# A change to a kernel

A Trainium2 kernel in Tile for eight cores. Each change is traced through the code before it is run; then its result is given, and at the end why.

## The inputs

From the reference program:

~~~python
kernel_name = 'mk_decoder_postln_d1_seqx_r2_c605c0'
~~~

The reference program's inputs, by name, type and shape, before any split over the cores:

~~~text
x: bfloat16 [8, 512, 512]
ctx_1024: bfloat16 [8, 120, 512]
L0_attn_Wq: bfloat16 [512, 512]
L0_attn_Wk: bfloat16 [512, 512]
L0_attn_Wv: bfloat16 [512, 512]
L0_attn_Wo: bfloat16 [512, 512]
L0_attn_bo: bfloat16 [512]
L0_xattn_Wq: bfloat16 [512, 512]
L0_xattn_bq: bfloat16 [512]
L0_xattn_Wk: bfloat16 [512, 512]
L0_xattn_bk: bfloat16 [512]
L0_xattn_Wv: bfloat16 [512, 512]
L0_xattn_bv: bfloat16 [512]
L0_xattn_Wo: bfloat16 [512, 512]
L0_xattn_bo: bfloat16 [512]
L0_ffn_Wq: bfloat16 [512, 512]
L0_ffn_keys: bfloat16 [4, 128, 2, 64]
L0_ffn_down_embed: bfloat16 [8192, 512]
L0_ffn_up_embed: bfloat16 [8192, 512]
L0_ffn_Wg: bfloat16 [2048, 512]
L0_ffn_Wu: bfloat16 [2048, 512]
L0_ffn_Wd: bfloat16 [512, 2048]
~~~

## The kernel

This version passes the check below.

~~~python
import numpy as np
import ml_dtypes
import concourse.bass as bass
import concourse.tile as tile
from concourse import mybir
BF = mybir.dt.bfloat16
F32 = mybir.dt.float32
U32 = mybir.dt.uint32
ACT = mybir.ActivationFunctionType
ALU = mybir.AluOpType
AX = mybir.AxisListType
N_CORES = 8
EPS = 1e-5
NG = 16
PLAN = [((0, 18), (18, 44), (66, 30), (62, 40)), ((8, 37), (45, 50), (105, 30), (106, 40)),
        ((35, 45), (85, 50), (145, 30), (150, 38)), ((75, 50), (130, 50), (180, 20), (190, 38))]
def input_shard_spec():
    cores = ("core_a", "core_b", "hbm")
    spec = {"x": (cores, None, None), "ctx_1024": (cores, None, None), "L0_ffn_Wd": (None, cores)}
    for n in ("L0_attn_Wq", "L0_attn_Wk", "L0_attn_Wv", "L0_attn_Wo", "L0_xattn_Wq", "L0_xattn_Wk", "L0_xattn_Wv",
              "L0_xattn_Wo", "L0_ffn_Wq", "L0_ffn_Wg", "L0_ffn_Wu"):
        spec[n] = (cores, None) if n in ("L0_ffn_Wg", "L0_ffn_Wu") else (("core_a", "core_b"), "hbm")
    return spec
def _consts():
    bf = ml_dtypes.bfloat16
    p = np.arange(128)
    ident = np.eye(128, dtype=np.float32)
    rotT = np.zeros((128, 128), np.float32)
    for j in range(64):
        rotT[2 * j + 1, 2 * j] = -1.0
        rotT[2 * j, 2 * j + 1] = 1.0
    sel = np.zeros((128, 4, 128), np.float32)
    for g in range(4):
        for c in range(4):
            sel[32 * g + c, c, :] = 1.0
    keep = np.where(p[None, :] >= p[:, None], 3.0e38, 0.0).astype(np.float32)
    inv = 1.0 / 10000.0 ** (np.arange(0, 32, 2, dtype=np.float32) / 32.0)
    ang = np.arange(512, dtype=np.float32)[None, :] * inv[(p % 32) // 2][:, None]
    cs = np.cos(ang).astype(np.float32)
    sn = np.sin(ang).astype(np.float32)
    mneg = np.where(p[:, None] >= p[None, :], 0.0, -320000.0).astype(np.float32)
    io8 = np.tile(np.arange(8, dtype=np.float32)[None, :], (128, 1))
    ident4 = np.repeat(ident, 4, axis=1)
    cb = np.concatenate([ident, rotT, sel.reshape(128, 512), keep, cs, mneg, ident4], axis=1).astype(bf)
    cf = np.concatenate([sn, io8], axis=1).astype(np.float32)
    return cb, cf
def kernel(tc: tile.TileContext, ins: dict, outs: list) -> None:
    nc = tc.nc
    V, S, G, T = nc.vector, nc.scalar, nc.gpsimd, nc.tensor
    out = outs[0]
    x_d = ins["x"][0]
    ctx_d = ins["ctx_1024"][0]
    cb_np, cf_np = _consts()
    cb_d = nc.inline_tensor(cb_np, "const_b")
    cf_d = nc.inline_tensor(cf_np, "const_f")
    from contextlib import ExitStack
    es = ExitStack()
    with es:
        const = es.enter_context(tc.sbuf_pool(name="const", bufs=1))
        wpool = es.enter_context(tc.sbuf_pool(name="w", bufs=1))
        work = es.enter_context(tc.sbuf_pool(name="work", bufs=2))
        ps_s = es.enter_context(tc.psum_pool(name="ps_s", bufs=3))
        ps_c = es.enter_context(tc.psum_pool(name="ps_c", bufs=2))
        ps_m = es.enter_context(tc.psum_pool(name="ps_m", bufs=2))
        ps_y = es.enter_context(tc.psum_pool(name="ps_y", bufs=1))
        dram = es.enter_context(tc.tile_pool(name="dram", bufs=1, space=bass.MemoryType.DRAM))
        table = dram.tile([8192, 1024], BF, name="table")
        stage_cm = tc.sbuf_pool(name="stage", bufs=1)
        stage = stage_cm.__enter__()
        GROUP = [list(range(8))]
        cb = const.tile([128, 2048], BF, name="cb")
        nc.sync.dma_start(out=cb[:], in_=cb_d[:, :])
        n1 = stage.tile([128, 4, 256], BF, name="n3", bufs=2)
        for a, wn in enumerate(("L0_attn_Wq", "L0_attn_Wk", "L0_attn_Wv", "L0_attn_Wo")):
            (nc.sync if a % 2 == 0 else nc.scalar).dma_start(out=n1[:, a, :], in_=ins[wn][:, :])
        x_b = const.tile([128, 4, 512], BF, name="x_b")
        nc.sync.dma_start(out=x_b[:], in_=x_d.rearrange("(c p) d -> p c d", p=128))
        cf = const.tile([128, 520], F32, name="cf")
        nc.scalar.dma_start(out=cf[:], in_=cf_d[:, :])
        ident = cb[:, 0:128]
        rotT = cb[:, 128:256]
        sel = cb[:, 256:768].rearrange("p (c n) -> p c n", c=4)
        keep = cb[:, 768:896]
        cosT = cb[:, 896:1408]
        sinT = cf[:, 0:512]
        mneg = cb[:, 1408:1536]
        ident4 = cb[:, 1536:2048].rearrange("p (m k) -> p m k", k=4)
        io8 = cf[:, 512:520]
        evac_n = [0]
        def evac(dst, src, scale=None):
            evac_n[0] += 1
            if scale is not None:
                S.activation(dst, src, ACT.Copy, scale=scale)
            elif evac_n[0] % 2:
                S.copy(dst, src)
            else:
                V.tensor_copy(dst, src)
        def gather_all(dst, src):
            with tc.collective(replica_groups=GROUP, shared_outs=[dst], sems=1) as cc:
                (recv,) = cc.sems
                cc.remote_dma_broadcast_einops(dst, src, remote_sem=recv, repeat="R p f -> S p R f")
                cc.wait_inc(recv, 16, acquire=[dst])
        def transpose_into(dst, srcs):
            n = srcs[0].shape[0]
            pt = ps_m.tile([128, 4, 128], BF, name="mm")
            for k, src in enumerate(srcs):
                T.transpose(pt[:, k, 0:n], src, ident[0:n, 0:n])
            return pt[:, 0:len(srcs), 0:n]
        m1 = stage.tile([128, 8, 128], BF, name="m1")
        for a in range(2):
            evac(m1[:, 4 * a:4 * a + 4], transpose_into(None, [n1[:, 2 * a + b, k * 128:(k + 1) * 128] for b in range(2) for k in range(2)]))
        E1 = wpool.tile([128, 8, 1024], BF, name="E1")
        gather_all(E1[:], m1[:].rearrange("p j o -> p (j o)"))
        E1v = E1[:].rearrange("p (c h) (w k o) -> p w h k c o", h=2, w=4, k=2)
        def lhs_w(E, w, c, k):
            return E[:, w, k // 2, k % 2, c, :]
        def rhs_w(E, w, k):
            return E[:, w, k // 2, k % 2]
        xT = stage.tile([128, 4, 512], BF, name="xT")
        for c in range(4):
            evac(xT[:, c, :], transpose_into(None, [x_b[:, t, c * 128:(c + 1) * 128] for t in range(4)]).rearrange("p a b -> p (a b)"))
        n2 = stage.tile([128, 5, 256], BF, name="n2")
        for a, wn in enumerate(("L0_xattn_Wk", "L0_xattn_Wv", "L0_xattn_Wq", "L0_xattn_Wo", "L0_ffn_Wq")):
            nc.sync.dma_start(out=n2[:, a, :], in_=ins[wn][:, :])
        m2 = stage.tile([128, 10, 128], BF, name="m2")
        for js in ((0, 1, 2, 3), (4, 5, 6, 7), (8, 9)):
            evac(m2[:, js[0]:js[-1] + 1, :], transpose_into(None, [n2[:, j // 2, (j % 2) * 128:(j % 2 + 1) * 128] for j in js]))
        E2 = wpool.tile([128, 8, 1280], BF, name="E2")
        gather_all(E2[:], m2[:].rearrange("p j o -> p (j o)"))
        E2v = E2[:].rearrange("p (c h) (w k o) -> p w h k c o", h=2, w=5, k=2)
        m3 = stage.tile([128, 3072], BF, name="m3")
        for j, wn in enumerate(("L0_ffn_Wg", "L0_ffn_Wu")):
            n3 = stage.tile([128, 2, 512], BF, name="n3", bufs=2)
            nc.scalar.dma_start(out=n3[:], in_=ins[wn].rearrange("(h p) i -> p h i", p=128))
            for h in range(2):
                dst = m3[:, j * 1024:(j + 1) * 1024].rearrange("p (k h o) -> p h k o", k=4, h=2)[:, h]
                evac(dst, transpose_into(None, [n3[:, h, k * 128:(k + 1) * 128] for k in range(4)]))
        n4 = stage.tile([128, 4, 256], BF, name="n3", bufs=2)
        nc.scalar.dma_start(out=n4[:], in_=ins["L0_ffn_Wd"].rearrange("(c p) f -> p c f", p=128))
        for h in range(2):
            evac(m3[:, 2048 + h * 512:2048 + (h + 1) * 512].rearrange("p (c d) -> p c d", c=4),
                 transpose_into(None, [n4[:, c, h * 128:(h + 1) * 128] for c in range(4)]), 0.5)
        E3 = wpool.tile([128, 8, 3072], BF, name="E3")
        gather_all(E3[:], m3[:])
        pid = nc.sync.partition_id()
        tview = table[:, :].rearrange("(r p a j) d -> a p r (j d)", r=8, p=128, a=4)
        for a in range(4):
            tt = stage.tile([128, 2, 1024], BF, name="tt")
            for j, wn in enumerate(("L0_ffn_down_embed", "L0_ffn_up_embed")):
                src = ins[wn][bass.ds(pid * 1024, 1024), :].rearrange("(p a j) d -> a p j d", p=128, a=4)[a]
                nc.sync.dma_start(out=tt[:, :, j * 512:(j + 1) * 512], in_=src)
            gather_all(tview[a], tt[:].rearrange("p j d -> p (j d)"))
        brow = const.tile([128, 512], BF, name="brow")
        for g, wn in enumerate(("L0_attn_bo", "L0_xattn_bo", "L0_xattn_bv", "L0_xattn_bq")):
            nc.scalar.dma_start(out=brow[32 * g:32 * g + 1, :], in_=ins[wn][:].unsqueeze(0))
        def ones(g, n=128):
            return sel[32 * g:32 * g + 1, 0, 0:n]
        bk = const.tile([128, 4], BF, name="bk")
        with nc.allow_non_contiguous_dma("small bias"):
            nc.scalar.dma_start(out=bk[:], in_=ins["L0_xattn_bk"][:].rearrange("(c p) -> p c", p=128))
        SC2 = float(32 ** -0.5)
        kT = const.tile([128, 4, 512], BF, name="kT")
        qT_all = const.tile([128, 4, 512], BF, name="qT_all")
        v_a = const.tile([128, 4, 16, 33], BF, name="v_a")
        G.memset(v_a[:], 1.0)
        m_bufs = []
        for n in range(2):
            mb = const.tile([128, 128], BF, name="m_sb%d" % n)
            G.memset(mb[:], 0.0)
            m_bufs.append(mb)
        def rsqrt(dst, var):
            ve = work.tile([128, 1], F32, name="ve")
            V.tensor_scalar(ve[:], var, EPS, None, ALU.add)
            yi = work.tile([128, 1], U32, name="yi")
            V.tensor_scalar(yi[:], ve[:].bitcast(U32), -0.5, 1597463007.0, ALU.mult, ALU.add)
            cur = yi[:].bitcast(F32)
            a = work.tile([128, 1], F32, name="nra")
            b = work.tile([128, 1], F32, name="nrb")
            for n in range(2):
                V.scalar_tensor_tensor(a[:], cur, ve[:], cur, ALU.mult, ALU.mult)
                V.tensor_scalar(b[:], a[:], -0.5, 1.5, ALU.mult, ALU.add)
                if n < 1:
                    nx = work.tile([128, 1], F32, name="nrc")
                    V.tensor_tensor(nx[:], cur, b[:], ALU.mult)
                    cur = nx[:]
                else:
                    V.tensor_tensor(dst, cur, b[:], ALU.mult)
        def layernorm_stats(y):
            st = work.tile([128, 6], F32, name="st")
            V.bn_stats(st[:], y)
            ag = work.tile([128, 2], F32, name="ag")
            V.bn_aggr(ag[:], st[:])
            rs = work.tile([128, 1], F32, name="rs")
            rsqrt(rs[:], ag[:, 1:2])
            nm = work.tile([128, 1], F32, name="nm")
            V.scalar_tensor_tensor(nm[:], ag[:, 0:1], -1.0, rs[:], ALU.mult, ALU.mult)
            return ag, rs, nm
        def attention(i, qT, keys, vals, nkt, kp, masked_tile):
            self_attn = kp == 128
            ps, pn = (ps_m, "mm") if self_attn else (ps_c, "C")
            m_sb = m_bufs[0 if self_attn else 1]
            m_v = m_sb[:].rearrange("p (g c) -> p g c", g=4)
            if self_attn:
                nk = nkt * 128
                for c in range(4):
                    for gp2 in range(2):
                        sp = [ps_s.tile([128, 512], F32, name="S") for j in range(2)]
                        for j in range(2):
                            g = gp2 * 2 + j
                            T.matmul(sp[j][:, 0:nk], lhsT=qT[32 * g:32 * g + 32, c, :],
                                     rhs=keys[32 * g:32 * g + 32, c, 0:nk], start=True, stop=False)
                        for j in range(2):
                            T.matmul(sp[j][:, nk - 128:nk], lhsT=ident, rhs=mneg, start=False, stop=True)
                        for j in range(2):
                            V.tensor_reduce(m_v[:, 2 * gp2 + j, c:c + 1], sp[j][:, 0:nk], AX.X, ALU.max, negate=True)
                        yield
            else:
                for gp2 in range(2):
                    sp = [ps_c.tile([128, 512], F32, name="C") for j in range(2)]
                    sv = [s[:].rearrange("p (c k) -> p c k", c=4)[:, :, 0:kp] for s in sp]
                    for c in range(4):
                        for j in range(2):
                            g = gp2 * 2 + j
                            T.matmul(sv[j][:, c, :], lhsT=qT[32 * g:32 * g + 32, c, :],
                                     rhs=keys[32 * g:32 * g + 32, c, 0:kp], start=(c == 0 or not masked_tile), stop=not masked_tile)
                    if masked_tile:
                        for j in range(2):
                            T.matmul(sv[j], lhsT=ident, rhs=mneg[:, 0:kp].unsqueeze(1).to_broadcast([128, 4, kp]),
                                     start=False, stop=True)
                    for j in range(2):
                        V.tensor_reduce(m_v[:, 2 * gp2 + j, 0:4], sv[j], AX.X, ALU.max, negate=True)
                    yield
            mp = ps.tile([128, 4, 128], BF, name=pn)
            T.transpose(mp[:, 0, :], m_sb[:], ident)
            mT = work.tile([128, 128], BF, name="mT")
            V.tensor_copy(mT[:], mp[:, 0, :])
            o_sb = work.tile([128, 512], BF, name="o_sb")
            yield
            def normalize(ov, h0):
                rc = work.tile([128, 8], F32, name="rc")
                V.reciprocal(rc[:], ov[:, :, 32])
                V.tensor_tensor(o_sb[:, h0 * 32:h0 * 32 + 256].rearrange("p (h e) -> p h e", h=8), ov[:, :, 0:32],
                                rc[:].unsqueeze(2).to_broadcast([128, 8, 32]), ALU.mult)
            if self_attn:
                for c in range(4):
                    Pt = work.tile([128, 2048], BF, name="P")
                    P = Pt[:, 0:4 * nk].rearrange("p (g k q) -> p g k q", g=4, k=nkt)
                    for gp2 in range(2):
                        sp = [ps_s.tile([128, 512], F32, name="S") for j in range(2)]
                        for kt in range(nkt):
                            for j in range(2):
                                g = gp2 * 2 + j
                                r = slice(32 * g, 32 * g + 32)
                                T.matmul(sp[j][:, kt * 128:(kt + 1) * 128], lhsT=keys[r, c, kt * 128:(kt + 1) * 128],
                                         rhs=qT[r, c, :], start=(kt == 0), stop=False)
                        for kt in range(nkt):
                            for j in range(2):
                                g = gp2 * 2 + j
                                r = slice(32 * g, 32 * g + 32)
                                T.matmul(sp[j][:, kt * 128:(kt + 1) * 128], lhsT=sel[r, c, :],
                                         rhs=mT[r, :], start=False, stop=(kt == nkt - 1))
                        for j in range(2):
                            S.activation(P[:, 2 * gp2 + j].rearrange("p k q -> p (k q)"), sp[j][:, 0:nk], ACT.Exp, scale=1.0 / 32.0)
                        yield
                    pm = P[:, :, nkt - 1, :]
                    V.tensor_tensor(pm, pm, keep.unsqueeze(1).to_broadcast([128, 4, 128]), ALU.min)
                    if c % 2 == 0:
                        o = ps_m.tile([128, 512], F32, name="mm")
                        ov = o[:, 0:264].rearrange("p (h e) -> p h e", h=8)
                    for g in range(4):
                        for kt in range(nkt):
                            T.matmul(ov[:, (c % 2) * 4 + g, :], lhsT=P[:, g, kt, :], rhs=vals[:, kt, 4 * c + g, :],
                                     start=(kt == 0), stop=(kt == nkt - 1))
                    if c % 2 == 1:
                        normalize(ov, 8 * (c // 2))
                        yield
            else:
                Pt = work.tile([128, 2048], BF, name="P2", bufs=1)
                P = Pt[0:kp].rearrange("p (h q) -> p h q", h=16)
                for gp2 in range(2):
                    sp = [ps_c.tile([128, 512], F32, name="C") for j in range(2)]
                    for c in range(4):
                        for j in range(2):
                            g = gp2 * 2 + j
                            r = slice(32 * g, 32 * g + 32)
                            T.matmul(sp[j][0:kp, c * 128:(c + 1) * 128], lhsT=keys[r, c, 0:kp], rhs=qT[r, c, :],
                                     start=(c == 0), stop=False)
                    for c in range(4):
                        for j in range(2):
                            g = gp2 * 2 + j
                            r = slice(32 * g, 32 * g + 32)
                            T.matmul(sp[j][0:kp, c * 128:(c + 1) * 128], lhsT=sel[r, c, 0:kp], rhs=mT[r, :],
                                     start=False, stop=(c == 3))
                    pd = P.rearrange("p (c g) q -> p g c q", g=4)
                    for j in range(2):
                        S.activation(pd[:, 2 * gp2 + j], sp[j][0:kp, :].rearrange("p (c q) -> p c q", c=4), ACT.Exp, scale=SC2)
                    yield
                if masked_tile:
                    V.tensor_tensor(P, P, keep[0:kp, :].unsqueeze(1).to_broadcast([kp, 16, 128]), ALU.min)
                for hf in range(2):
                    o = ps_c.tile([128, 512], F32, name="C")
                    ov = o[:, 0:264].rearrange("p (h e) -> p h e", h=8)
                    for hh in range(8):
                        T.matmul(ov[:, hh, :], lhsT=P[:, hf * 8 + hh, :], rhs=vals[0:kp, 0, hf * 8 + hh, :],
                                 start=True, stop=True)
                    normalize(ov, 8 * hf)
                yield
            return transpose4(o_sb[:], "oT", ps, pn)
        def transpose4(src, name, ps, pn):
            pt = ps.tile([128, 4, 128], BF, name=pn)
            for c in range(4):
                T.transpose(pt[:, c, :], src[:, c * 128:(c + 1) * 128], ident)
            dst = work.tile([128, 4, 128], BF, name=name, bufs={"hT": 3, "oT": 2}.get(name, 1))
            S.copy(dst[:], pt[:])
            return dst
        ctx_b = stage.tile([128, 512], BF, name="ctx_b")
        nc.sync.dma_start(out=ctx_b[0:120, :], in_=ctx_d)
        k2T = const.tile([128, 4, 120], BF, name="k2T")
        v2 = const.tile([128, 1, 16, 33], BF, name="v2")
        G.memset(v2[:], 1.0)
        kn = stage.tile([128, 2, 4, 64], BF, name="kn")
        for p in range(2):
            nc.sync.dma_start(out=kn[:, p], in_=ins["L0_ffn_keys"][:, :, p, :].rearrange("h k n -> k h n"))
        keysT = const.tile([128, 2, 2, 128], BF, name="keysT")
        def prep_cross():
            ctxT = stage.tile([128, 4, 120], BF, name="ctxT")
            V.tensor_copy(ctxT[:], transpose_into(None, [ctx_b[0:120, c * 128:(c + 1) * 128] for c in range(4)]))
            pk = ps_m.tile([128, 512], F32, name="mm")
            pkv = pk[:].rearrange("p (c k) -> p c k", c=4)
            for c in range(4):
                for i in range(4):
                    T.matmul(pkv[:, c, 0:120], lhsT=lhs_w(E2v, 0, c, i), rhs=ctxT[:, i, :],
                             start=(i == 0), stop=(i == 3))
            V.tensor_tensor(k2T[:], pkv[:, :, 0:120], bk[:].unsqueeze(2).to_broadcast([128, 4, 120]), ALU.add)
            pv = ps_m.tile([128, 512], F32, name="mm")
            for i in range(4):
                T.matmul(pv[0:120, :], lhsT=ctxT[:, i, :], rhs=rhs_w(E2v, 1, i), start=(i == 0), stop=False)
            T.matmul(pv[0:120, :], lhsT=ones(2, 120), rhs=brow[64:65, :], start=False, stop=True)
            S.copy(v2[0:120, 0, :, 0:32], pv[0:120, :].rearrange("p (h e) -> p h e", h=16))
        def prep_route():
            V.tensor_copy(keysT[:].rearrange("p a b k -> p (a b) k"), transpose_into(None, [
                kn[:, p, 2 * hh:2 * hh + 2, :].rearrange("k r n -> k (r n)") for p in range(2) for hh in range(2)]))
        def qkv():
            for c in range(4):
                for w, dst in ((0, qT_all), (1, kT)):
                    pq = ps_m.tile([128, 512], F32, name="mm")
                    for k in range(4):
                        T.matmul(pq[:], lhsT=lhs_w(E1v, w, c, k), rhs=xT[:, k, :], start=(k == 0), stop=(k == 3))
                    qb = stage.tile([128, 512], BF, name="qb", bufs=2)
                    S.copy(qb[:], pq[:])
                    pr = ps_m.tile([128, 512], F32, name="mm")
                    T.matmul(pr[:], lhsT=rotT, rhs=qb[:], start=True, stop=True)
                    t1 = stage.tile([128, 512], BF, name="t1", bufs=2)
                    t2 = stage.tile([128, 512], BF, name="t2", bufs=2)
                    V.tensor_tensor(t1[:], qb[:], cosT, ALU.mult)
                    V.tensor_tensor(t2[:], pr[:], sinT, ALU.mult)
                    V.tensor_tensor(dst[:, c, :], t1[:], t2[:], ALU.add)
            for i in range(4):
                pv = ps_m.tile([128, 512], F32, name="mm")
                for k in range(4):
                    T.matmul(pv[:], lhsT=xT[:, k, i * 128:(i + 1) * 128], rhs=rhs_w(E1v, 2, k), start=(k == 0), stop=(k == 3))
                S.copy(v_a[:, i, :, 0:32], pv[:].rearrange("p (h e) -> p h e", h=16))
        def out_proj_ln(oT, WT, g, resid_b, resid, nm_):
            ps, pn = (ps_m, "mm") if nm_ == "x1" else (ps_c, "C")
            py = ps.tile([128, 512], F32, name=pn)
            T.matmul(py[:], lhsT=ones(g), rhs=brow[32 * g:32 * g + 1, :], start=True, stop=False)
            if resid_b is not None:
                T.matmul(py[:], lhsT=ident, rhs=resid_b, start=False, stop=False)
            for c in range(4):
                T.matmul(py[:], lhsT=oT[:, c, :], rhs=WT(c), start=False, stop=(c == 3))
            if resid is not None:
                y = work.tile([128, 512], F32, name="y", bufs=1)
                V.tensor_tensor(y[:], py[:], resid[:], ALU.add)
            else:
                y = py
            yield
            ag, rs, nm = layernorm_stats(y[:])
            xnb = work.tile([128, 512], BF, name=nm_ + "b", bufs=3 if nm_ == "x2" else 2)
            S.activation(xnb[:], y[:], ACT.Identity, bias=nm[:], scale=rs[:])
            xn = work.tile([128, 512], F32, name=nm_, bufs=1 if nm_ == "x2" else 2)
            if nm_ == "x2":
                V.tensor_scalar(xn[:], y[:], ag[:, 0:1], rs[:], ALU.subtract, ALU.mult)
            else:
                S.activation(xn[:], y[:], ACT.Identity, bias=nm[:], scale=rs[:])
            yield
            return xn, xnb
        def self_block(i):
            oT = yield from attention(i, qT_all[:, :, i * 128:(i + 1) * 128], kT, v_a, i + 1, 128, True)
            yield
            st[i]["x1"] = yield from out_proj_ln(oT, lambda c: rhs_w(E1v, 3, c), 0, x_b[:, i, :], None, "x1")
        def cross_block(i):
            x1, x1b = st[i]["x1"]
            x1T = transpose4(x1b[:], "x1T", ps_c, "C")
            yield
            pq = ps_c.tile([128, 512], F32, name="C")
            for c in range(4):
                for k in range(4):
                    T.matmul(pq[:, c * 128:(c + 1) * 128], lhsT=lhs_w(E2v, 2, c, k),
                             rhs=x1T[:, k, :], start=(c == 0 and k == 0), stop=False)
            for c in range(4):
                T.matmul(pq[:, c * 128:(c + 1) * 128], lhsT=brow[96:97, c * 128:(c + 1) * 128], rhs=ones(3), start=False, stop=(c == 3))
            q2 = work.tile([128, 4, 128], BF, name="q2", bufs=1)
            S.copy(q2[:], pq[:].rearrange("p (c t) -> p c t", c=4))
            yield
            oT = yield from attention(i, q2, k2T, v2, 1, 120, i == 0)
            yield
            st[i]["x2"] = yield from out_proj_ln(oT, lambda c: rhs_w(E2v, 3, c), 1, None, x1, "x2")
        def route(i):
            x2, x2b = st[i]["x2"]
            x2lo = work.tile([128, 512], BF, name="x2lo", bufs=3)
            V.tensor_tensor(x2lo[:], x2[:], x2b[:], ALU.subtract)
            hT = transpose4(x2b[:], "hT", ps_c, "C")
            lT = transpose4(x2lo[:], "lT", ps_c, "C")
            st[i]["hT"] = hT
            yield
            pq = ps_c.tile([128, 512], F32, name="C")
            for c in range(4):
                for k in range(4):
                    for n, src in ((0, hT), (1, lT)):
                        T.matmul(pq[:, c * 128:(c + 1) * 128], lhsT=lhs_w(E2v, 4, c, k),
                                 rhs=src[:, k, :], start=(k == 0 and n == 0), stop=(k == 3 and n == 1))
            qh = work.tile([128, 512], BF, name="qh", bufs=1)
            S.copy(qh[:], pq[:])
            ql = work.tile([128, 512], BF, name="ql", bufs=1)
            V.tensor_tensor(ql[:], pq[:], qh[:], ALU.subtract)
            yield
            sm = [ps_c.tile([128, 512], F32, name="C") for r in range(2)]
            for p in range(2):
                for hh in range(2):
                    c = 2 * p + hh
                    for n, q in ((0, qh), (1, ql)):
                        for r in range(2):
                            rr = slice(64 * r, 64 * r + 64)
                            T.matmul(sm[r][:, c * 128:(c + 1) * 128], lhsT=q[rr, c * 128:(c + 1) * 128],
                                     rhs=keysT[rr, p, hh, :], start=(n == 0), stop=(n == 1))
            sv = work.tile([128, 2, 4, 8], F32, name="sv")
            si = work.tile([128, 2, 4, 8], U32, name="si")
            for p in range(2):
                for h in range(4):
                    hh, r = h // 2, h % 2
                    src = sm[r][:, (2 * p + hh) * 128:(2 * p + hh + 1) * 128]
                    V.max(sv[:, p, h, :], src)
                    V.max_index(si[:, p, h, :], sv[:, p, h, :], src)
                yield
            yield
            alls = work.tile([128, 4, 8, 8], F32, name="alls", bufs=1)
            V.tensor_tensor(alls[:], sv[:, 0].unsqueeze(3).to_broadcast([128, 4, 8, 8]),
                            sv[:, 1].unsqueeze(2).to_broadcast([128, 4, 8, 8]), ALU.add)
            ts = work.tile([128, 4, 8], F32, name="ts")
            tp = work.tile([128, 4, 8], U32, name="tp")
            for h in range(4):
                a = alls[:, h].rearrange("p a b -> p (a b)")
                V.max(ts[:, h, :], a)
                V.max_index(tp[:, h, :], ts[:, h, :], a)
            yield
            eq = work.tile([128, 32, 8], F32, name="eq", bufs=1)
            cc = [None, None]
            for n in range(2):
                pi = work.tile([128, 32], U32, name="pi%d" % n)
                if n == 0:
                    V.tensor_scalar(pi[:], tp[:].rearrange("p a b -> p (a b)"), 3, None, ALU.logical_shift_right)
                else:
                    V.tensor_scalar(pi[:], tp[:].rearrange("p a b -> p (a b)"), 7, None, ALU.bitwise_and)
                V.tensor_tensor(eq[:], pi[:].unsqueeze(2).to_broadcast([128, 32, 8]),
                                io8.unsqueeze(1).to_broadcast([128, 32, 8]), ALU.is_equal)
                V.tensor_tensor(eq[:].rearrange("p (h k) i -> p h k i", h=4), eq[:].rearrange("p (h k) i -> p h k i", h=4),
                                si[:, n].unsqueeze(2).to_broadcast([128, 4, 8, 8]), ALU.mult)
                ci = work.tile([128, 32], F32, name="ci%d" % n)
                V.tensor_reduce(ci[:], eq[:], AX.X, ALU.add)
                cc[n] = ci
            ef = work.tile([128, 32], F32, name="ef")
            V.scalar_tensor_tensor(ef[:], cc[0][:], 128.0, cc[1][:], ALU.mult, ALU.add)
            ei = work.tile([128, 32], U32, name="ei")
            V.tensor_scalar(ei[:], ef[:], 8191.0, None, ALU.min)
            d = work.tile([128, 4, 8], F32, name="d")
            V.tensor_tensor(d[:], ts[:], ts[:, :, 0:1].to_broadcast([128, 4, 8]), ALU.subtract)
            S.activation(d[:], d[:], ACT.Exp)
            dn = work.tile([128, 4], F32, name="dn")
            V.tensor_reduce(dn[:], d[:], AX.X, ALU.add)
            V.reciprocal(dn[:], dn[:])
            pw = work.tile([128, 4, 8], F32, name="pw")
            V.scalar_tensor_tensor(pw[:], d[:], 0.5, dn[:].unsqueeze(2).to_broadcast([128, 4, 8]), ALU.mult, ALU.mult)
            st[i]["r"] = (x2b, ei, pw, x2lo)
            yield
        def experts(i):
            x2b, ei, pw, x2lo = st[i]["r"]
            y = ps_y.tile([128, 512], F32, name="Y")
            T.matmul(y[:], lhsT=ident, rhs=x2b[:], start=True, stop=False)
            T.matmul(y[:], lhsT=ident, rhs=x2lo[:], start=False, stop=False)
            w = work.tile([128, 32], F32, name="wdot")
            cf_ = work.tile([128, 32], BF, name="coef")
            pwf = pw[:].rearrange("p h k -> p (h k)")
            for h in range(8):
                if h == 6:
                    act = st[i]["act"]
                    for f in range(16):
                        T.matmul(y[:], lhsT=act[:, f, :], rhs=E3[:, f // 2, 2048 + (f % 2) * 512:2048 + (f % 2) * 512 + 512],
                                 start=False, stop=False)
                rows = []
                for k in range(4):
                    s = h * 4 + k
                    gt = gp.tile([128, 1024], BF, name="gt")
                    off = bass.IndirectOffsetOnAxis(ap=ei[:, s:s + 1], axis=0)
                    G.indirect_dma_start(out=gt[:], out_offset=None, in_=table[:, :], in_offset=off)
                    rows.append(gt)
                    junk = work.tile([128, 512], BF, name="junk", bufs=4)
                    V.tensor_tensor(junk[:], gt[:, 0:512], x2b[:], ALU.mult)
                    S.activation(junk[:], junk[:], ACT.Copy, accum_out=w[:, s:s + 1])
                hs = slice(h * 4, h * 4 + 4)
                t8 = work.tile([128, 4], F32, name="t8")
                S.activation(t8[:], w[:, hs], ACT.Tanh, scale=0.5)
                V.scalar_tensor_tensor(t8[:], t8[:], 1.0, w[:, hs], ALU.add, ALU.mult)
                V.tensor_tensor(cf_[:, hs], t8[:], pwf[:, hs], ALU.mult)
                dg = work.tile([128, 128, 4], BF, name="dg", bufs=2)
                V.tensor_tensor(dg[:], ident4, cf_[:, hs].unsqueeze(1).to_broadcast([128, 128, 4]), ALU.mult)
                for k in range(4):
                    T.matmul(y[:], lhsT=dg[:, :, k], rhs=rows[k][:, 512:1024], start=False, stop=(h == 7 and k == 3))
                yield
            st[i]["y"] = y
        def mlp(i):
            hT = st[i]["hT"]
            act = work.tile([128, 16, 128], BF, name="act", bufs=1)
            for fb in range(4):
                gu = [ps_s.tile([128, 512], F32, name="S") for j in range(2)]
                for j in range(2):
                    for f in range(4):
                        ff = fb * 4 + f
                        for k in range(4):
                            T.matmul(gu[j][:, f * 128:(f + 1) * 128], lhsT=E3[:, ff // 2, j * 1024 + k * 256 + (ff % 2) * 128:j * 1024 + k * 256 + (ff % 2) * 128 + 128],
                                     rhs=hT[:, k, :], start=(k == 0), stop=(k == 3))
                th = work.tile([128, 512], F32, name="th", bufs=1)
                S.activation(th[:], gu[0][:], ACT.Tanh, scale=0.5)
                V.scalar_tensor_tensor(th[:], th[:], 1.0, gu[0][:], ALU.add, ALU.mult)
                V.tensor_tensor(act[:, fb * 4:fb * 4 + 4, :].rearrange("p f t -> p (f t)"), th[:], gu[1][:], ALU.mult)
                yield
            st[i]["act"] = act
        def finish(i):
            y = st[i]["y"]
            ag, rs, nm = layernorm_stats(y[:])
            mine = work.tile([128, 512], BF, name="mine")
            S.activation(mine[:], y[:], ACT.Identity, bias=nm[:], scale=rs[:])
            every = dram.tile([128, 8, 512], BF, name="every%d" % i)
            with tc.collective(replica_groups=[list(range(8))], shared_outs=[every[:]], sems=1) as cc:
                (recv,) = cc.sems
                cc.remote_dma_broadcast_einops(every[:], mine[:], remote_sem=recv, repeat="R p f -> S p R f")
                cc.wait_inc(recv, 16, acquire=[every[:]])
            nc.sync.dma_start(out=out[:, i * 128:(i + 1) * 128, :].rearrange("r p d -> p r d"), in_=every[:])
        st = [{} for _ in range(4)]
        def seq(*gens):
            for g in gens:
                yield from g
        def merge(streams):
            live = [[r, g, t, d / n] for r, g, t, d, n in streams]
            while live:
                cur = min((e for e in live if e[0]()), key=lambda e: e[2])
                try:
                    next(cur[1])
                    cur[2] += cur[3]
                except StopIteration:
                    live.remove(cur)
        def lazy(fn, i):
            yield from fn(i)
        qkv()
        prep_cross()
        prep_route()
        stage_cm.__exit__(None, None, None)
        gp = es.enter_context(tc.sbuf_pool(name="gath", bufs=NG, reuse_waits="tile"))
        def has(i, key):
            return lambda: key in st[i]
        def ex_fin(i):
            yield from experts(i)
            finish(i)
        streams = []
        for i in range(4):
            (a, b), (c, d), (e, f), (g, h) = PLAN[i]
            streams.append((lambda: True, self_block(i), a, b, 22))
            streams.append((has(i, "x1"), seq(lazy(cross_block, i), lazy(route, i)), c, d, 18))
            streams.append((has(i, "hT"), mlp(i), e, f, 4))
            streams.append((lambda i=i: "r" in st[i] and "act" in st[i] and (i == 0 or "y" in st[i - 1]), ex_fin(i), g, h, 8))
        merge(streams)
~~~

## The check

Each version is built for the chip and then run in the instruction-level simulator with its race detector on. The run must end, and the outputs must be finite and agree with the reference within bounds. A version can fail by a data race, a semaphore race, a deadlock, NaN or inf, wrong values, a read of memory that it has not written, or a refusal by the build. The simulator fills memory that was never written with NaN and refuses most reads of bytes that still belong to an earlier tile. Tile gives a tile its slot at its first write; tiles of one tag take their slots in the order in which the code first writes them, while other ready work may be reordered; a deadlock over slots is found when the kernel is built.

## Change 1, to the kernel above

~~~diff
--- before.py
+++ after.py
@@ -149,7 +149,7 @@
             for j, wn in enumerate(("L0_ffn_down_embed", "L0_ffn_up_embed")):
                 src = ins[wn][bass.ds(pid * 1024, 1024), :].rearrange("(p a j) d -> a p j d", p=128, a=4)[a]
                 nc.sync.dma_start(out=tt[:, :, j * 512:(j + 1) * 512], in_=src)
-            gather_all(tview[a], tt[:].rearrange("p j d -> p (j d)"))
+            nc.sync.dma_start(out=table[a*128:(a+1)*128, :], in_=tt[:, 0, :])
         brow = const.tile([128, 512], BF, name="brow")
         for g, wn in enumerate(("L0_attn_bo", "L0_xattn_bo", "L0_xattn_bv", "L0_xattn_bq")):
             nc.scalar.dma_start(out=brow[32 * g:32 * g + 1, :], in_=ins[wn][:].unsqueeze(0))
@@ -501,7 +501,8 @@
                     s = h * 4 + k
                     gt = gp.tile([128, 1024], BF, name="gt")
                     off = bass.IndirectOffsetOnAxis(ap=ei[:, s:s + 1], axis=0)
-                    G.indirect_dma_start(out=gt[:], out_offset=None, in_=table[:, :], in_offset=off)
+                    G.indirect_dma_start(out=gt[:, 0:512], out_offset=None, in_=ins["L0_ffn_down_embed"][:, :], in_offset=off)
+                    G.indirect_dma_start(out=gt[:, 512:1024], out_offset=None, in_=ins["L0_ffn_up_embed"][:, :], in_offset=off)
                     rows.append(gt)
                     junk = work.tile([128, 512], BF, name="junk", bufs=4)
                     V.tensor_tensor(junk[:], gt[:, 0:512], x2b[:], ALU.mult)
~~~

### Trace

1. The hunks in order.
   - Hunk 1, the table loop `for a in range(4)`: `gather_all(tview[a], ...)` becomes a plain sync-queue DMA from `tt[:, 0, :]` to `table[a*128:(a+1)*128, :]`. It touches stage tag `tt` (bufs=1), DRAM tile `table`, and four collectives with one `recv` semaphore each.
   - Hunk 2, in `experts`: one indirect gather of 1024 columns from `table` becomes two gathers of 512 columns from `ins["L0_ffn_down_embed"]` and `ins["L0_ffn_up_embed"]`, into halves of `gt`. It touches pool `gath` (16 slots), `ei` and the Pool DMA queue.

2. Shapes in hunk 1. `tt` is [128, 2, 1024], so `tt[:, 0, :]` is [128, 1024]. The destination for a=0 is rows 0..127, for a=2 rows 256..383, for a=3 rows 384..511, each of 1024 columns. Both sides are BF and no cast arises, so the sync queue is legal. The four row ranges are disjoint.

3. Who fills `tt[:, 0, :]` before that read? The inner loop writes `tt[:, :, 0:512]` for j=0 and `tt[:, :, 512:1024]` for j=1, which covers all 1024 columns. Tile orders the store after both loads. With bufs=1, the next `tt` waits for the release of the previous one, which depends on the store. No unwritten byte is read.

4. `table` now receives only 512 of its 8192 rows, and those rows are a partial and misplaced image. Does anything still read it? The only other use was `in_=table[:, :]` in `experts`, and hunk 2 deletes that. `tview` is built and left unused. The bad contents therefore reach nothing.

5. The removed waits: each `gather_all` held `cc.wait_inc(recv, 16, acquire=[dst])` for its own `tview[a]`. Of the data, those waits guarded only the table. E1, E2, E3 and each `every%d` keep their own collective and wait, and every core drops the same four. No surviving wait counts an increment from the removed ones.

6. Are the input embeds whole on each core? `input_shard_spec` names neither of them. The kept line `ins[wn][bass.ds(pid * 1024, 1024), :]` for pid 7 reads rows 7168..8191, so each core holds 8192 rows. The half-tile width j*512..(j+1)*512 gives 512 columns. `V.tensor_scalar(ei[:], ef[:], 8191.0, None, ALU.min)` bounds the index at the last row.

7. Does index e still name the same expert? In the old layout `(r p a j)`, row e = r*1024 + p*8 + a*2 + j, while the source row was pid*1024 plus `(p a j)` in the same order. For r=1, p=2, a=3, j=1 both are 1024+16+6+1 = 1047. The old table kept row order, with down in columns 0..511 and up in 512..1023. The new gathers put down in `gt[:, 0:512]` and up in `gt[:, 512:1024]`, so the values are identical.

8. Legality of the gathers: source in DRAM, destination an SBUF slice with 128 partitions and a contiguous 512-element run, offset `ei[:, s:s + 1]` of [128, 1], both sides bf16. They are issued from GpSimd, where the Trainium skill places indirect DMAs. Source row step is 512, derived from the new operand's own shape.

9. Slots of `gt`: s=0..15 take the 16 slots; s=16 reuses the first. Could the second gather of a tile overwrite bytes still being read? The slot is taken at the first write, after the old tile's release, which depends on all accessors: the DVE product on 0:512 and the matmul `rhs=rows[k][:, 512:1024]`. Both gathers belong to the new tile and sit on one Pool sequencer; a wait is met there before dispatch, so the later one is issued after it as well. The same holds for bytes formerly in `stage`. How `reuse_waits` is built is not printed.

10. Can the two gathers race with each other or with readers? Their byte ranges are disjoint. The DVE read depends on the first, the PE read on the second, and Tile makes a semaphore wait for each. Completion order between the two DMAs is thus immaterial.

11. Deadlock: a row group needs 4 slots of 16, as before. The Pool queue has two DMAs per slot rather than one; neither waits for a later tile. Each moves 128 rows, small beside the descriptor carveout.

12. Weighing: no fault was found. The riskiest new access is the second gather into a reused `gt` slot, closed by tile-wide release and Pool issue order; for values, the row order of step 7 closes the matter. The forecast is a pass, with the table store left as dead work.

Verdict before the run: it passes the check (chance of passing: 88 in 100).

### Result

The version passed the check.

## Why change 1 passed

A near version produced NaN or inf:

~~~text
concourse.bass_interp.WorkerFailure: Worker process crashed during simulation: 1 (exit code 1), 2 (exit code 1), 3 (exit code 1), 4 (exit code 1), 5 (exit code 1), 6 (exit code 1), 7 (exit code 1), 8 (exit code 1)
Worker 1 raised bass_rust.NonfiniteError: table_117 has 129024 nan elements, 98.4375% of the runs that the gather moves
(The other workers' errors are in this exception's `raised`, and on stderr.)
~~~

From that version to this one:

~~~diff
--- before.py
+++ after.py
@@ -502,5 +502,6 @@
                     gt = gp.tile([128, 1024], BF, name="gt")
                     off = bass.IndirectOffsetOnAxis(ap=ei[:, s:s + 1], axis=0)
-                    G.indirect_dma_start(out=gt[:], out_offset=None, in_=table[:, :], in_offset=off)
+                    G.indirect_dma_start(out=gt[:, 0:512], out_offset=None, in_=ins["L0_ffn_down_embed"][:, :], in_offset=off)
+                    G.indirect_dma_start(out=gt[:, 512:1024], out_offset=None, in_=ins["L0_ffn_up_embed"][:, :], in_offset=off)
                     rows.append(gt)
                     junk = work.tile([128, 512], BF, name="junk", bufs=4)
~~~

The easiest break was the table. Hunk 1's `nc.sync.dma_start(out=table[a*128:(a+1)*128, :], in_=tt[:, 0, :])` fills only rows 0 to 511 of 8192, and in the wrong places. The near version kept that store and still gathered with `in_=table[:, :]`. Its message counts 129024 NaN elements, which is 126 rows of 1024 out of 128, or 98.4375%: in that gather all but two indices hit rows nobody had written.

The printed hunk takes that read away. The gathers use `ins["L0_ffn_down_embed"][:, :]` and `ins["L0_ffn_up_embed"][:, :]`, which the host fills, so no read of `table` remains and its bad contents reach nothing.

The values hold because the old table kept expert order: row r*1024 + p*8 + a*2 + j on both sides, down in columns 0 to 511, up in the rest. Neither embed is in `input_shard_spec`, and `bass.ds(pid * 1024, 1024)` on core 7 reaches row 8191, so each core has every row that `ei`, capped at 8191, can name.

The deciding rule comes from the check and the message: a gathered row must have been written. The dropped `cc.wait_inc(recv, 16, acquire=[dst])` acquired only the table, and no surviving wait counts an increment from the removed collectives.

The trace in hindsight. The forecast was right, and by the right cause. Step 4 decided it: the 512 written rows do no harm because hunk 2 removes the only reader. Steps 6 and 7 closed the values; row 1047 recounts the same on both sides. Step 9 left open how `reuse_waits="tile"` is built; the pass settles for the simulator that the two gathers into one reused `gt` slot are ordered after the old tile's accessors. Step 6's full height of the embeds was inferred from the slice and the missing spec entries, and the agreement with the reference supports it. Step 11's remark on descriptor space for twice as many Pool DMAs was an estimate; on a chip it is not run.

To carry over. When a change stops filling a gather table completely, look for every remaining read of that table; if the gather moves to the source tensors, check that each core holds all rows and that the old table kept the same row and column order.
